# A change to a kernel

A Trainium2 kernel in raw Bass. Each change is traced through the code before it is run; then its result is given, and at the end why.

## The inputs

The reference program's inputs, by name, type and shape:

~~~text
x: float32 [2, 64, 1024]
ctx_4096: float32 [2, 1024, 1024]
L0_xattn_x1_scale: float32 [1]
L0_xattn_x1_zp: float32 [1]
L0_xattn_x2_scale: float32 [1]
L0_xattn_x2_zp: float32 [1]
L0_attn_in_proj_w: float32 [18560, 1024]
L0_attn_conv_w: float32 [10240, 1, 4]
L0_attn_conv_b: float32 [10240]
L0_attn_dt_bias: float32 [128]
L0_attn_A_log: float32 [128]
L0_attn_D: float32 [128]
L0_attn_norm_w: float32 [8192]
L0_attn_out_proj_w: float32 [1024, 8192]
L0_ffn_base_W: float32 [1024, 1024]
L0_ffn_router_W: float32 [8, 1024]
L0_ffn_lora_A: float32 [8, 1024, 16]
L0_ffn_lora_B: float32 [8, 16, 1024]
L1_xattn_W_lin1: float32 [128, 512]
L1_xattn_b_lin1: float32 [128]
L1_xattn_W_lin2: float32 [128, 512]
L1_xattn_b_lin2: float32 [128]
L1_xattn_W_conv1: float32 [64, 128]
L1_xattn_W_conv2: float32 [128, 128]
L1_xattn_W_conv3: float32 [64, 256]
L1_attn_weight: float32 [1024, 1024]
L1_attn_mask: int32 [1024, 1024]
L1_ffn_w12: float32 [2048, 1024]
L1_ffn_b12: float32 [2048]
L1_ffn_w3: float32 [1024, 1024]
L1_ffn_b3: float32 [1024]
~~~

## The kernel

This version passes the check below. Parts that the changes do not touch are left out, as marked.

~~~python
from contextlib import ExitStack
import concourse.bass as bass
from concourse import mybir
F32 = mybir.dt.float32
F16 = mybir.dt.float16
BF16 = mybir.dt.bfloat16
I32 = mybir.dt.int32
ALU = mybir.AluOpType
ACT = mybir.ActivationFunctionType
AX = mybir.AxisListType.X
P = 128
B, L, D = 2, 64, 1024
T = B * L
KC = D // P
HALF = 512
EPS = 1e-5
HOLD = 5
# ... lines 18 to 20 left out
NH, HD, NG, NS, CK = 128, 64, 8, 128, 4
DIN = NH * HD
GH = NH // NG
GB = DIN // NG // P
# ... lines 25 to 28 left out
C = 64
NM = 4
WIN = 10
NHEAD = 4
CH = C // NHEAD
NT = N // P
BITS = 10
def fcopy(ap, dims, offset=0):
    return bass.AP(tensor=ap.tensor, offset=ap.offset + offset, ap=[list(ap.ap[0])] + [list(d) for d in dims])
class Kit:
    def __init__(self, nc, ctx):
        self.nc, self.ctx = nc, ctx
    def sb(self, name, shape, dt, ctx=None):
        return (ctx or self.ctx).enter_context(self.nc.sbuf_tensor(name, shape, dt))
    def sem(self, name):
        return self.ctx.enter_context(self.nc.semaphore(name))
# ... lines 45 to 47 left out
        self.stat, self.std, self.turned, self.copied = k.norm_stat, k.norm_std, k.norm_turned, k.norm_copied
        self.stats = lambda count: 6 * nth + count
# ... lines 50 to 54 left out
def norm_vector(nc, v, k, n):
# ... lines 56 to 60 left out
    for i in range(2):
        cols = slice(i * HALF, (i + 1) * HALF)
        nc.vector.tensor_scalar(k.h[:, cols], k.x[:, cols], k.mv[:, 0:1], k.rstd[:, 0:1], ALU.subtract, ALU.mult).then_inc(n.stat, 1)
def hold_clock(nc, k, bank, count):
    for _ in range(count):
        nc.tensor.matmul(k.ps[:, bank, 0:P], k.ident[:, :], k.ident[:, :], start=True, stop=True)
# ... lines 67 to 71 left out
def norm_tensor(nc, pe, k, n, banks=(0, 1)):
    for i in range(2):
        pe.wait_ge(n.stat, n.stats(5 + i))
        for j in range(4):
            c = 4 * i + j
            mm = nc.tensor.transpose(k.ps[:, banks[i], j * P:(j + 1) * P], k.h[:, c * P:(c + 1) * P], k.ident[:, :])
        mm.then_inc(n.turned, 1)
def norm_copy_scalar(nc, act, k, n, banks=(0, 1)):
    act.wait_ge(n.turned, n.turns(1))
    nc.scalar.copy(k.hT[:, 0:4, :], k.ps[:, banks[0], :].rearrange("p (c t) -> p c t", t=P)).then_inc(n.copied, 1)
def norm_copy_vector(nc, v, k, n, banks=(0, 1)):
# ... lines 83 to 91 stand in the diff
        q1z = k.sb("q1z", [P, B, KC, T], BF16, ctx)
        onesz = k.sb("onesz", [P, B, T], BF16, ctx)
        sc = k.sb("scales", [P, 4], F32, ctx)
        rec = k.sb("rec", [P, 2], F32, ctx)
        off = k.sb("off", [P, 2], F32, ctx)
        s12 = k.sb("s12", [P, 1], F32, ctx)
        rsum = k.sb("rsum", [P, 1], F32, ctx)
        rowb = k.sb("rowb", [P, 2], F32, ctx)
        crow = k.sb("crow", [B * 3 * NT, P], F32, ctx)
        s_x, s_sc, s_co = k.sem("q_x_in"), k.sem("q_scales_in"), k.sem("q_coords_in")
        s_ctx = [k.sem(f"q_ctx_in{i}") for i in range(BUFS)]
        s_const, s_const0 = k.sem("q_const"), k.sem("q_const0")
        s_prm, s_aff, s_clip, s_q2 = k.sem("q_params"), k.sem("q_affine"), k.sem("q_clip"), k.sem("q_q2")
        s_q1, s_q1t, s_q1z = k.sem("q_q1"), k.sem("q_q1t"), k.sem("q_q1z")
        s_mm, s_fin = k.sem("q_mm"), k.sem("q_fin")
        s_ct = k.sem("q_coords_turned")
        n = Norm(k, 0)
        acc = lambda h: k.ps[:, 2 + h, :]
        csum = lambda h: k.ps[:, 4 + h, :]
        block = ctx.enter_context(nc.Block())
        @block.sync
        def _(sp):
# ... lines 114 to 116 left out
            for b in range(B):
                sp.dma_start(crow[b * 3 * NT:(b + 1) * 3 * NT, :],
                             dr["ctx_4096"][b, 0:3, :].rearrange("c (t p) -> (c t) p", p=P)).then_inc(s_co, 16)
            for c in range(CHUNKS):
# ... lines 121 to 130 stand in the diff
        def _(pool):
            nc.gpsimd.memset(k.ident[:, :], 0.0).then_inc(s_const0, 1)
# ... lines 133 to 145 left out
        def _(v):
# ... lines 147 to 161 left out
            v.wait_ge(s_q1, 2)
            nc.vector.tensor_scalar(q1[:, :], q1f, ROUND, ROUND + QMID, ALU.add, ALU.subtract).then_inc(s_q1, 1)
            v.wait_ge(s_q1, 3)
            nc.vector.tensor_reduce(rsum[:, :], q1[:, :], AX, ALU.add).then_inc(s_q1, 1)
# ... lines 166 to 197 stand in the diff
            act.wait_ge(s_const0, 4)
# ... lines 199 to 201 left out
            for c in range(CHUNKS):
                if c == 2:
                    act.wait_ge(s_q1t, 1)
                    act.wait_ge(s_const, 4)
# ... lines 206 to 212 stand in the diff
        def _(pe):
            pe.wait_ge(s_const, 3)
            pe.wait_ge(s_co, 32)
            nc.tensor.transpose(k.ps[:, 7, 0:B * 3 * NT], crow[:, :], k.ident[0:B * 3 * NT, 0:B * 3 * NT]).then_inc(s_ct, 1)
# ... lines 217 to 223 left out
            for c in range(CHUNKS):
                b, k0 = c // (CHUNKS // B), c % (CHUNKS // B) * KPC
                pe.wait_ge(s_q2, c + 1)
                for to, left in ((csum, lambda kc: onesz[:, b, :]), (acc, lambda kc: q1z[:, b, kc, :])):
                    for kc in range(k0, k0 + KPC):
                        first, last = b == 0 and kc == 0, b == B - 1 and kc == KC - 1
                        for h in range(2):
# ... lines 231 to 236 stand in the diff
class SortKeys:
# ... lines 238 to 248 left out
        vec, w = self.nc.vector, self.w
# ... lines 250 to 252 left out
        vec, w, link = self.nc.vector, self.w, self.link
# ... lines 254 to 272 left out
        vec, link = self.nc.vector, self.link
        X = [self.flat(1, i) for i in range(3)]
# ... lines 275 to 287 left out
        vec, w, link = self.nc.vector, self.w, self.link
        X = [self.flat(1, i) for i in range(3)]
# ... lines 290 to 292 left out
        link(vec.scalar_tensor_tensor(out=t1, in0=X[2], scalar=1, in1=X[2], op0=SHR, op1=XOR))
# ... lines 294 to 305 left out
        link(vec.scalar_tensor_tensor(out=key, in0=axis(0), scalar=2, in1=axis(2), op0=SHL, op1=OR))
        link(vec.scalar_tensor_tensor(out=key, in0=axis(1), scalar=1, in1=key, op0=SHL, op1=OR))
        top_bit = 1 << (3 * BITS - 1)
        link(vec.tensor_scalar(w.spread[:, 0:NM * B * NT], w.key[:, :], top_bit, 1, AND, SHL))
        link(vec.scalar_tensor_tensor(out=self.k.keys[:, :].bitcast(I32), in0=w.key[:, :], scalar=top_bit,
                                      in1=w.spread[:, 0:NM * B * NT], op0=XOR, op1=OR))
# ... lines 312 to 315 left out
def stage_mixer(nc, k, dr):
# ... lines 317 to 319 left out
    with ExitStack() as ctx:
        sb = lambda name, shape, dt=F32: k.sb(name, shape, dt, ctx)
        xpad = sb("xpad", [P, GB, B, TP])
        xc = sb("xc", [P, GB, T])
# ... lines 324 to 338 left out
        gstd, grs = sb("group_std", [P, 1]), sb("group_rs", [P, 1])
# ... lines 340 to 349 left out
        w.rows = sb("w_rows", [P, NM * B * NT])
        sem = lambda name: k.sem(f"m_{name}")
# ... lines 352 to 364 left out
        s_var, s_out, s_std, s_rs, s_xup = sem("var"), sem("out"), sem("group_std"), sem("group_rs"), sem("x_updated")
        n = Norm(k, 1)
        keyd = nc.dram_tensor("keys_scratch", [NM * B, N], F32).ap()
        ps = k.ps
# ... lines 369 to 417 left out
        def _(pe):
            norm_tensor(nc, pe, k, n)
            pe.wait_ge(n.copied, n.copies)
            def project(weights, q, blocks):
                bank = q % 2
# ... lines 423 to 435 left out
            nc.tensor.transpose(ps[:, 2, 0:P], dtq[:, :], k.ident[:, :])
            nc.tensor.transpose(ps[:, 2, P:2 * P], dta[:, :], k.ident[:, :]).then_inc(s_dtt, 1)
# ... lines 438 to 445 stand in the diff
                    before_h1(g)
# ... lines 447 to 453 stand in the diff
                if first:
# ... lines 455 to 461 left out
            def group(g, first, final=False):
# ... lines 463 to 495 left out
                for h in range(GH):
                    for b in range(B):
                        rows = slice(b * L, (b + 1) * L)
# ... lines 499 to 505 left out
            with pe.Fori(1, NG - 1) as g:
# ... lines 507 to 514 stand in the diff
            norm_copy_scalar(nc, act, k, n)
# ... lines 516 to 539 left out
            def after_out(g):
                act.wait_ge(s_var, g + 1)
                nc.scalar.activation(gstd[:, :], ps[:, 4, 0:1], ACT.Sqrt, bias=k.eps[:, 0:1], scale=1.0 / (GB * P)).then_inc(s_std, 1)
# ... lines 543 to 576 left out
            group(0, True)
            with act.Fori(1, NG - 1) as g:
                group(g, False)
            group(NG - 1, False, True)
            after_out(NG - 1)
        @block.vector
        def _(v):
            norm_vector(nc, v, k, n)
# ... lines 585 to 636 left out
            def rank(g):
                vec.tensor_copy(kcol[:, :], k.keys[:, bass.ds(g * NT, NT)]).then_inc(s_rk, 1)
                v.wait_ge(s_krow, 16 * (g + 1))
                v.wait_ge(s_rk, 25 * g + 2)
                for t in range(NT):
                    col, u = kcol[:, t:t + 1], t % 2
                    if t >= 2:
                        v.wait_ge(s_rk, 25 * g + 4 + 3 * (t - 2))
                    if t:
                        vec.tensor_scalar(junk[:, u, 0:t * P], krow[:, 0:t * P], col, None, ALU.is_le, ALU.add,
                                          accum_out=racc[:, t, 0:1]).then_inc(s_rk, 1)
                    vec.tensor_scalar(junk[:, u, t * P:N], krow[:, t * P:N], col, None, ALU.is_lt, ALU.add,
                                      accum_out=racc[:, t, 1:2]).then_inc(s_rk, 1)
                    vec.scalar_tensor_tensor(out=junk_eq[:, u, :], in0=krow[:, t * P:(t + 1) * P], scalar=col, in1=tri_s[:, :],
                                             op0=ALU.is_equal, op1=ALU.mult, accum_out=racc[:, t, 2:3]).then_inc(s_rk, 1)
                v.wait_ge(s_rk, 25 * g + 25)
                vec.tensor_reduce(k.rank[:, bass.ds(g * NT, NT)], racc[:, :, :], AX, ALU.add).then_inc(s_rk, 1)
# ... lines 654 to 660 stand in the diff
                v.wait_ge(s_out, 2 * g + 2)
                if not (isinstance(g, int) and g == 0):
# ... lines 663 to 669 stand in the diff
                    v.wait_ge(s_yn, 2 * g)
# ... lines 671 to 684 left out
                    v.wait_ge(s_Y, g)
# ... lines 686 to 701 stand in the diff
                for j in range(GB):
# ... lines 703 to 708 stand in the diff
            with v.Fori(1, NG - 1) as g:
                group(g, False)
# ... lines 711 to 717 stand in the diff
        @block.gpsimd
        def _(pool):
            gp = nc.gpsimd
            gp.memset(tri_le[:, :], 1.0).then_inc(s_const0, 1)
# ... lines 722 to 729 left out
            for b in range(B):
                rows, cols = slice(b * L, (b + 1) * L), slice(b * L, (b + 1) * L)
# ... lines 732 to 739 left out
            def scaled_steps(g, first):
                if first:
                    pool.wait_ge(s_dtc, 2)
                else:
                    pool.wait_ge(s_seg, g)
                gp.tensor_tensor(seg_rhs[:, :, :], fcopy(adt_tok[:, bass.ds(g * GH, GH)], [[1, GH], [0, L]]),
                                 fcopy(tri_le[:, :], [[0, GH], [1, L]]), ALU.mult).then_inc(s_rhs, 1)
            def load_keys(g, first):
                if not first:
                    pool.wait_ge(s_rk, 25 * g + 1)
                    pool.wait_ge(s_msum, g)
                row = keyd[bass.ds(g, 1), :]
                pool.dma_start(krow[:, :], bass.AP(tensor=row.tensor, offset=row.offset, ap=[[0, P], [1, N]])).then_inc(s_krow, 16)
                pool.dma_start(mchunk[:, :], dr["mask_t"][bass.ds(g * P, P), :]).then_inc(s_mch, 16)
            def gated(g, first):
                for h in range(2):
                    pool.wait_ge(s_z, 8 * g + 4 * h + 4)
                    if not first and h == 0:
                        pool.wait_ge(s_ysq, g)
                    half = lambda x: x[:, 4 * h:4 * h + 4, :].rearrange("p j t -> p (j t)")
                    gp.tensor_tensor(half(y), half(z), half(sgate), ALU.mult).then_inc(s_y, 1)
                pool.wait_ge(s_ysq, g + 1)
                for i, n in enumerate((4, 2, 1)):
                    if i:
                        pool.wait_ge(s_sq, 3 * g + i)
                    flat = lambda at: ysq[:, at:at + n, :].rearrange("p j t -> p (j t)")
                    gp.tensor_tensor(flat(0), flat(0), flat(n), ALU.add).then_inc(s_sq, 1)
            pool.wait_ge(s_ext, 2)
            gp.partition_all_reduce(w.allmax[:, :], w.ext[:, :], P, bass.bass_isa.ReduceOp.max).then_inc(s_allmax, 1)
# ... lines 769 to 774 stand in the diff
                pool.dma_start(bass.AP(tensor=keyd.tensor, offset=keyd.offset + q * row, ap=[[P, row], [row * P, 2], [1, row]]),
                               w.rows[q * row:(q + 1) * row, :].rearrange("c (a p) -> c a p", a=2)).then_inc(s_kd, 16)
# ... lines 777 to 783 stand in the diff
            load_keys(NG - 1, False)
            gated(NG - 1, False)
# ... lines 786 to 788 left out
        sb = lambda name, shape, dt=F32: k.sb(name, shape, dt, ctx)
        prob, nmax, esum, ersum = sb("prob", [P, NE]), sb("nmax", [P, 1]), sb("esum", [P, 1]), sb("ersum", [P, 1])
        gt, eq, before = sb("gt", [P, NE, NE]), sb("eq", [P, NE, NE]), sb("before", [P, NE, NE])
        place, wsel = sb("place", [P, NE]), sb("wsel", [P, NE])
        mid, midT = sb("mid", [P, ER]), sb("midT", [P, T])
        sem = lambda name: k.sem(f"e_{name}")
# ... lines 795 to 797 left out
        ps = k.ps
# ... lines 799 to 878 left out
def stage_sparse_linear_and_ffn(nc, k, dr, out):
    MB = D // P
    with ExitStack() as ctx:
        sb = lambda name, shape, dt=F32: k.sb(name, shape, dt, ctx)
# ... lines 883 to 886 left out
        sem = lambda name: k.sem(f"f_{name}")
        s_w12 = [sem(f"w12_in{i}") for i in range(4)]
        s_b, s_c = sem("bias_in"), sem("const")
        s_sp, s_x, s_up, s_gate, s_x4, s_out, s_fin, s_store = (sem(i) for i in ("sparse", "x", "up", "gate", "x4", "out", "fin", "stored"))
        n5, n6 = Norm(k, 4), Norm(k, 5)
        ps = k.ps
# ... lines 893 to 955 left out
        def _(v):
            norm_vector(nc, v, k, n5)
            norm_copy_vector(nc, v, k, n5)
            for c in range(2):
                cols = slice(c * HALF, (c + 1) * HALF)
# ... lines 961 to 972 left out
            for c in range(2):
                cols = slice(c * HALF, (c + 1) * HALF)
                v.wait_ge(s_out, c + 1)
                nc.vector.tensor_tensor(k.x[:, cols], ps[:, 6 + c, :], k.x[:, cols], ALU.add).then_inc(s_fin, 1)
STEP, TRIO = 24, 3
STEPS = -(-N // STEP)
LEAD = WIN // 2
ROWS = TRIO * WIN
COLS = STEP * WIN
LASTN = N - LEAD - (STEPS - 1) * STEP + LEAD
# ... lines 983 to 989 stand in the diff
PHASES = 4
FIRST = 2 * PHASES
# ... lines 992 to 998 stand in the diff
def rank_column(layer, j):
# ... lines 1000 to 1003 left out
class CloudConstants:
    def __init__(self, k):
        self.iota = k.sb("iota", [P, N], F16)
# ... lines 1007 to 1013 stand in the diff
        self.lin_n, self.lin_c = k.sb("lin_n", [P, 2, 2, P], F32), k.sb("lin_c", [P, 2, NM, P], F32)
        self.conv, self.blin = k.sb("conv_t", [P, 2, P], F32), k.sb("b_lin", [P, 2, 1], F32)
        self.filled, self.shaped = k.sem("c_filled"), k.sem("c_shaped")
def cloud_constants(nc, pool, k, c):
    gp = nc.gpsimd
    for whole in (c.X[0], c.X[1], c.PP[0], c.PP[1], c.conv_d, c.blocks, c.f16, c.WC[0], c.WC[1]):
        gp.memset(whole[(slice(None),) * len(whole.shape)], 0.0).then_inc(c.filled, 1)
# ... lines 1021 to 1034 stand in the diff
        for m, cnt, value in ((c.rows_u[half, :].rearrange("p (s i) -> p s i", i=32), 4, 1.0), (c.cols_v[half, :, :], SLOTS, FAR)):
            gp.affine_select(out=m, in_=m, compare_op=ALU.is_ge, fill=0.0, base=0, pattern=[[0, cnt], [1, m.shape[2]]],
                             channel_multiplier=-WIN).then_inc(c.shaped, 1)
            pool.wait_ge(c.shaped, made + 1)
# ... lines 1039 to 1047 left out
    pool.wait_ge(c.shaped, made)
class Cloud:
# ... lines 1050 to 1056 stand in the diff
        self.spl = slots(9, 1).bitcast(F16).rearrange("p (s t c) -> p s t c", s=2, t=NT)
        self.both = sb("f16_both", [P, B, N + STEP], F16)
# ... lines 1059 to 1062 left out
        self.fTr = k.ring[:, 0:4, :]
        self.S = [sb(f"S{u}", [P, 2 * SLOTS, ROWS]) for u in range(2)]
# ... lines 1065 to 1067 left out
        self.PC = [sb(f"P_turned{u}", [P, 2 * SLOTS, 32, 2], F16) for u in range(2)]
        self.XR = [x.rearrange("p (s d) -> p s d", s=SLOTS) for x in (slots(7 + u // 2, 1).bitcast(F16)[:, u % 2 * N:(u % 2 + 1) * N] for u in range(PHASES))]
        self.OT = [sb(f"OT{u}", [P, 2, B, COLS]) for u in range(2)]
# ... lines 1071 to 1077 stand in the diff
        self.f1, self.f2 = k.ring[:, 4, :], k.ring[:, 5:7, :]
        self.lin_n, self.lin_c, self.conv, self.blin = made.lin_n, made.lin_c, made.conv, made.blin
# ... lines 1080 to 1083 left out
def stage_cloud_layer(nc, k, dr, c, layer):
    O = C * layer
    nb = 1 if layer == 1 else B
    with ExitStack() as ctx:
        sem = lambda name: k.sem(f"c{layer}_{name}")
# ... lines 1089 to 1097 stand in the diff
        turned_order = [(half, a) for half in range(2) for a in range(2)]
        (s_X, s_S, s_max, s_sub, s_E, s_den, s_P, s_hi, s_lo, s_turned, s_xt, s_XR, s_PV, s_O, s_H, s_red) = c.step_sems
# ... lines 1100 to 1111 left out
        turns = n.turns if n else lambda count: count
        WC = c.WC[layer - 1]
# ... lines 1114 to 1120 stand in the diff
                body(it, lambda lag, it=it: (it - lag, (it - lag) % PHASES))
            with eng.Fori(FIRST // PHASES, (STEPS - LAST) // PHASES) as four:
# ... lines 1123 to 1128 left out
        after = lambda it, lag: not isinstance(it, int) or it >= lag
        @block.sync
        def _(sp):
            if layer == 1:
                for u in range(2):
                    sp.dma_start(c.PT[u][:, :, :, :, :].rearrange("p q s i w -> p q (s i w)"), fcopy(c.X[u][:, 0, :], [[0, 4], [1, N]])).then_inc(s_zero, 16)
            if layer == 1:
                sp.dma_start(c.conv_2[:, :], dr["conv3_last"]).then_inc(c.conv3_in, 16)
# ... lines 1137 to 1142 stand in the diff
                    for b in range(B):
                        sp.dma_start(c.both[to * C:(to + 1) * C, b, :], c.f16[b * C:(b + 1) * C, :]).then_inc(s_both, 16)
            def place(it, ph):
# ... lines 1146 to 1151 left out
                for q in range(4):
                    quad = slice(32 * q, 32 * q + 32)
                    sp.dma_start(c.PT[u][quad, q], c.PC[u][quad]).then_inc(s_PT[u], 16)
# ... lines 1155 to 1168 stand in the diff
                for a in range(2):
                    nc.tensor.matmul(ps[:, 6, a * O:(a + 1) * O], lin_n[:, a, :], conv[:, 0:O], start=True, stop=True)
                for m in range(NM):
                    nc.tensor.matmul(ps[:, 6, 2 * O:3 * O], lin_c[:, m, :], conv[:, 0:O], start=m == 0, stop=m == NM - 1)
# ... lines 1173 to 1188 stand in the diff
                for at in range(NT):
                    j = i * NT + at
# ... lines 1191 to 1195 left out
                    for pt in range(NT):
                        for s in range(2):
                            mm = nc.tensor.matmul(ps[:, (i + halves[0]) % 2, pt * C:(pt + 1) * C], c.perm[:, perm_buffer(layer, j), pt * P:(pt + 1) * P],
# ... lines 1199 to 1208 stand in the diff
                        g = i // NM * 4 + n_turned
                        if g >= 2:
                            pe.wait_ge(s_sc, sc0 + g - 1)
# ... lines 1212 to 1218 stand in the diff
            else:
                pe.wait_ge(s_both, 16 * 2 * B)
            def scores(it, ph):
# ... lines 1222 to 1226 left out
                X = c.X[ph % 2]
# ... lines 1228 to 1231 left out
                for slot in range(SLOTS):
                    ab, G = slot // 2, slot % 2
                    for q in range(4):
                        at = (G * 4 + q) * 32
# ... lines 1236 to 1240 left out
            def rows(it, ph):
# ... lines 1242 to 1296 left out
            if layer == 2:
                pe.wait_ge(c.conv3_in, 16 * (1 + B))
                pe.wait_ge(s_sub, t0 + STEPS)
                for half in range(2):
                    cols = slice(half * HALF, (half + 1) * HALF)
# ... lines 1302 to 1307 left out
        def _(act):
            sc = nc.scalar
            if layer == 1:
                norm_scalar(nc, act, k, n)
            for made, half in enumerate(halves):
                act.wait_ge(s_turn, turns(made + 1))
# ... lines 1314 to 1334 stand in the diff
                        act.wait_ge(s_st, st0 + g + 1)
                        sc.copy(c.fsT[:, a * B + b, half * HALF:(half + 1) * HALF], ps[:, 2 + g % 2, :]).then_inc(s_sc, 1)
# ... lines 1337 to 1371 left out
        def _(v):
# ... lines 1373 to 1375 left out
            def second_part(at, whole, first, made):
                v.wait_ge(s_spl, spl0 + made)
                vec.scalar_tensor_tensor(out=at, in0=whole, scalar=SCALE, in1=first, op0=ALU.mult, op1=ALU.subtract).then_inc(s_wc, 1)
            def weights():
                v.wait_ge(s_wp, wp0 + 1)
                for b in range(B):
                    at = b * C if layer == 1 else 0
                    vec.tensor_copy(c.WN[:, :, b, at:at + O], ps[:, 6, 0:2 * O].rearrange("p (a o) -> p a o", a=2)).then_inc(s_wc, 1)
                vec.tensor_copy(c.cb[:, :], ps[:, 6, 3 * P:3 * P + 1]).then_inc(s_wc, 1)
# ... lines 1385 to 1396 stand in the diff
                        vec.tensor_copy(WC[rows, :, b * C:(b + 1) * C], c.wparts[rows, :, 0:O]).then_inc(s_wc, 1)
                    else:
                        vec.tensor_copy(WC[rows, 0:2 - b, :], c.wparts[rows, b:3:2, 0:O]).then_inc(s_wc, 1)
            for made, half in enumerate(halves):
                second_part(c.spl[:, 1, 4 * half:4 * half + 4, :], ps[:, half, :].rearrange("p (c t) -> p c t", t=P),
                            c.spl[:, 0, 4 * half:4 * half + 4, :], made + 1)
            for j in range(PERMS, PRODUCTS):
# ... lines 1404 to 1411 stand in the diff
                    v.wait_ge(s_sum, 1)
# ... lines 1413 to 1422 left out
            def reduce(it, ph):
# ... lines 1424 to 1427 left out
                cols = LASTN * WIN if last else COLS
# ... lines 1429 to 1495 left out
        def _(pool):
# ... lines 1497 to 1503 stand in the diff
                    ab = a * B + b
                    ins = gp.tensor_tensor(fcopy(c.X[0][:, ab, :], [[B * STEP // TRIO * 32, count], [32, STEP // TRIO], [WIN, TRIO], [1, WIN]]),
# ... lines 1506 to 1508 left out
            def differences(it, ph):
# ... lines 1510 to 1525 left out
                if last:
                    gp.memset(c.X[u][:, :, LASTN // TRIO * 32 + LASTN % TRIO * WIN:], 0.0)
                    for i in range(cnt * TRIO, LASTN):
                        at = i // TRIO * 32 + i % TRIO * WIN
# ... lines 1530 to 1558 left out
        sb = lambda name, shape, dt=F32: k.sb(name, shape, dt, ctx)
        res = c.fsg[:, 0:NT // 2, :].rearrange("p t d -> p (t d)")
        stats, mv, std, rs = sb("o_stats", [P, 2, 6]), sb("o_mv", [P, 2]), sb("o_std", [P, 1]), sb("o_rs", [P, 1])
        sem = lambda name: k.sem(f"o_{name}")
        s_h, s_st, s_std, s_x = (sem(i) for i in ("h", "stat", "std", "x"))
        ps = k.ps
# ... lines 1565 to 1631 left out
    for layer, perm in ((1, (2, 0, 3, 1)), (2, (1, 3, 0, 2))):
# ... lines 1633 to 1648 left out
        k.ident = k.sb("ident", [P, P], F32)
# ... lines 1650 to 1659 left out
        k.rank = k.sb("rank", [P, NM * B * NT], F32)
        k.msum = k.sb("msum", [P, KC * 32], F32)
        k.ring_in = [k.sem(f"ring_in{i}") for i in range(6)]
        k.norm_stat, k.norm_std, k.norm_turned, k.norm_copied = (k.sem(f"norm_{i}") for i in ("stat", "std", "turned", "copied"))
        k.moe_in = k.sem("moe_in")
        k.coord_ready = k.sem("coord_ready")
        k.ps = ctx.enter_context(nc.psum_tensor("ps", [P, 8, HALF], F32))
        k.lin_in, k.wt_in, k.w3_in = k.sem("lin_in"), k.sem("wt_in"), k.sem("w3_in")
        k.cloud = CloudConstants(k)
        k.ring, k.wt = k.sb("ring", [P, 16, D], F32), k.sb("wt", [P, KC, D], F32)
        k.perm = k.ring[:, 16 - PERMS // 2:16, :].rearrange("p a n -> p (a n)").bitcast(F16).rearrange("p (u n) -> p u n", n=N)
# ... lines 1671 to 1675 left out
def kernel(**inputs):
# ... lines 1677 to 1681 left out
    dr = {n: nc.dram_tensor(f"in_{n}", a.shape, mybir.dt.from_np(a.dtype), kind="ExternalInput").ap() for n, a in arrays.items()}
# ... lines 1683 to 1686 left out
~~~

## The check

Each version is built for the chip and then run in the instruction-level simulator with its race detector on. The run must end, and the outputs must be finite and agree with the reference within bounds. A version can fail by a data race, a semaphore race, a deadlock, NaN or inf, wrong values, a read of memory that it has not written, or a refusal by the build. The simulator fills memory that was never written with NaN and refuses most reads of bytes that still belong to an earlier tile.

## Change 1, to the kernel above

~~~diff
--- before.py
+++ after.py
@@ -83,9 +83,10 @@
     v.wait_ge(n.turned, n.turns(2))
     nc.vector.tensor_copy(k.hT[:, 4:8, :], k.ps[:, banks[1], :].rearrange("p (c t) -> p c t", t=P)).then_inc(n.copied, 1)
 def stage_quantised_product(nc, k, dr):
-    CHUNKS, BUFS, KPC = 8, 4, 2
+    CHUNKS, BUFS, KPC = 8, 8, 2
     with ExitStack() as ctx:
-        cbuf = k.sb("ctx_chunks", [P, BUFS, KPC, D], F32, ctx)
+        early = k.sb("ctx_chunks", [P, BUFS // 2, KPC, D], F32, ctx)
+        cbuf = [early[:, i] for i in range(BUFS // 2)] + [k.ring[:, 8 + KPC * i:8 + KPC * (i + 1), :] for i in range(BUFS // 2)]
         q2 = k.sb("q2", [P, B, KC, D], BF16, ctx)
         q1f, tsum = k.wt[:, 1, :], k.wt[:, 2, :]
         q1 = k.sb("q1", [P, D], BF16, ctx)
@@ -121,10 +122,12 @@
                 if c >= BUFS:
                     sp.wait_ge(s_q2, c - BUFS + 1)
                 b, kc = c // (CHUNKS // B), c % (CHUNKS // B) * KPC
-                sp.dma_start(cbuf[:, c % BUFS], dr["ctx_4096"][b, kc * P:(kc + KPC) * P, :]
+                sp.dma_start(cbuf[c % BUFS], dr["ctx_4096"][b, kc * P:(kc + KPC) * P, :]
                              .rearrange("(k p) n -> p k n", p=P)).then_inc(s_ctx[c % BUFS], 16)
             sp.dma_start(k.wt[:, 0, :], dr["w_in"][144]).then_inc(k.ring_in[4], 16)
             for j in range(4):
+                if j >= 2:
+                    sp.wait_ge(s_q2, CHUNKS // 2 + 2 * (j - 1))
                 sp.dma_start(k.ring[:, 4 * j:4 * j + 4, :],
                              dr["w_in"][128 + 4 * j:132 + 4 * j].rearrange("j p c -> p j c")).then_inc(k.ring_in[j], 16)
         @block.gpsimd
@@ -166,32 +169,34 @@
             nc.vector.tensor_scalar(rowb[:, 0:1], off[:, 0:1], float(D), None, ALU.mult).then_inc(s_q1, 1)
             v.wait_ge(s_q1, 5)
             nc.vector.tensor_scalar(rowb[:, 1:2], rowb[:, 0:1], rsum[:, 0:1], off[:, 1:2], ALU.add, ALU.mult).then_inc(s_q1, 1)
+            nc.vector.tensor_tensor(off[:, 0:1], off[:, 0:1], s12[:, :], ALU.mult).then_inc(s_q1, 1)
+            v.wait_ge(s_q1, 7)
+            nc.vector.tensor_tensor(rowb[:, 0:1], rowb[:, 1:2], s12[:, :], ALU.mult).then_inc(s_q1, 1)
+            v.wait_ge(s_q1, 8)
+            nc.vector.tensor_scalar(k.x[:, :], k.x[:, :], rowb[:, 0:1], None, ALU.add).then_inc(s_q1, 1)
             v.wait_ge(s_ct, 1)
             nc.vector.tensor_copy(k.coord[:, :], k.ps[:, 7, 0:B * 3 * NT]).then_inc(k.coord_ready, 1)
             for c in range(CHUNKS):
                 b, kc = c // (CHUNKS // B), c % (CHUNKS // B) * KPC
-                buf = cbuf[:, c % BUFS]
+                buf = cbuf[c % BUFS]
                 v.wait_ge(s_aff, c + 1)
                 nc.vector.tensor_scalar(buf, buf, 0.0, QMAX, ALU.max, ALU.min).then_inc(s_clip, 1)
                 v.wait_ge(s_clip, c + 1)
                 nc.vector.tensor_scalar(q2[:, b, kc:kc + KPC, :], buf, ROUND, ROUND + QMID, ALU.add, ALU.subtract).then_inc(s_q2, 1)
             v.wait_ge(s_mm, 1)
-            v.wait_ge(s_q1, 6)
+            v.wait_ge(s_q1, 9)
             for h in range(2):
                 cols = slice(h * HALF, (h + 1) * HALF)
-                nc.vector.tensor_scalar(tsum[:, cols], csum(h), off[:, 0:1], rowb[:, 1:2], ALU.mult, ALU.add).then_inc(s_fin, 1)
+                nc.vector.scalar_tensor_tensor(out=tsum[:, cols], in0=csum(h), scalar=off[:, 0:1], in1=k.x[:, cols],
+                                               op0=ALU.mult, op1=ALU.add).then_inc(s_fin, 1)
             v.wait_ge(s_mm, 2)
             for h in range(2):
                 cols = slice(h * HALF, (h + 1) * HALF)
                 v.wait_ge(s_fin, h + 1)
-                nc.vector.tensor_tensor(tsum[:, cols], acc(h), tsum[:, cols], ALU.add).then_inc(s_fin, 1)
-            for h in range(2):
-                cols = slice(h * HALF, (h + 1) * HALF)
-                v.wait_ge(s_fin, h + 3)
-                nc.vector.scalar_tensor_tensor(out=k.x[:, cols], in0=tsum[:, cols], scalar=s12[:, 0:1], in1=k.x[:, cols],
+                nc.vector.scalar_tensor_tensor(out=k.x[:, cols], in0=acc(h), scalar=s12[:, 0:1], in1=tsum[:, cols],
                                                op0=ALU.mult, op1=ALU.add).then_inc(s_fin, 1)
             for h in range(2):
-                v.wait_ge(s_fin, h + 5)
+                v.wait_ge(s_fin, h + 3)
                 norm_statistics(nc, k, Norm(k, 1), h)
         @block.scalar
         def _(act):
@@ -206,7 +211,7 @@
                     turned = k.ps[:, 6, :].bitcast(BF16).rearrange("p (c t) -> p c t", t=T)
                     for b in range(B):
                         nc.scalar.copy(q1z[:, b, :, b * L:(b + 1) * L], turned[:, :, b * L:(b + 1) * L]).then_inc(s_q1z, 1)
-                buf = cbuf[:, c % BUFS]
+                buf = cbuf[c % BUFS]
                 act.wait_ge(s_ctx[c % BUFS], 16 * (c // BUFS + 1))
                 nc.scalar.activation(buf, buf, ACT.Identity, bias=sc[:, 3:4], scale=rec[:, 1:2]).then_inc(s_aff, 1)
         @block.tensor
@@ -231,6 +236,7 @@
                             mm = nc.tensor.matmul(to(h), left(kc), q2[:, b, kc, h * HALF:(h + 1) * HALF], start=first, stop=last)
                     if c == CHUNKS - 1:
                         mm.then_inc(s_mm, 1)
+            hold_clock(nc, k, 0, 8 * HOLD)
 KEY_STEPS = 10 + 7 + (BITS - 1) * (3 * 3 + 2 * 4) + 2 + 8 + 8 + 2 + 2 + 1
 SHL, SAR, SHR = ALU.logical_shift_left, ALU.arith_shift_right, ALU.logical_shift_right
 AND, OR, XOR = ALU.bitwise_and, ALU.bitwise_or, ALU.bitwise_xor
@@ -438,8 +444,8 @@
             def variance(g):
                 pe.wait_ge(s_sq, 3 * g + 3)
                 nc.tensor.matmul(ps[:, 4, 0:1], ysq[:, 0, :], ones[:, :], start=True, stop=True).then_inc(s_var, 1)
-            def out_projection(g, h, rows, before_h1=variance):
-                if h == 0:
+            def out_projection(g, h, rows, before_h1=variance, bank=6):
+                if h == 0 and bank == 6:
                     pe.wait_ge(s_xup, 2 * g)
                 pe.wait_ge(s_yn, 2 * g + h + 1)
                 if h and before_h1:
@@ -447,7 +453,7 @@
                 pe.wait_ge(k.ring_in[4 + h], 16 * (g + 2 - h))
                 for j in range(4 * h, 4 * h + 4):
                     for c in range(2):
-                        mm = nc.tensor.matmul(ps[:, 6 + c, :], rows[:, j, :], k.wt[:, j, c * HALF:(c + 1) * HALF],
+                        mm = nc.tensor.matmul(ps[:, bank + c, :], rows[:, j, :], k.wt[:, j, c * HALF:(c + 1) * HALF],
                                               start=j == 0, stop=j == GB - 1)
                 mm.then_inc(s_out, 1)
             def segments(g, first):
@@ -507,8 +513,8 @@
                 group(g, False)
             group(NG - 1, False, True)
             for h in range(2):
-                out_projection(NG - 1, h, xc)
-            hold_clock(nc, k, 0, 2 * HOLD)
+                out_projection(NG - 1, h, xc, bank=0)
+            hold_clock(nc, k, 2, 2 * HOLD)
         @block.scalar
         def _(act):
             norm_scalar(nc, act, k, n)
@@ -654,7 +660,7 @@
                 v.wait_ge(s_mch, 16 * (g + 1))
                 vec.tensor_reduce(k.msum[:, bass.ds(g * 32, 32)], mchunk[:, :].rearrange("p (b c) -> p b c", c=32), AX,
                                   ALU.add).then_inc(s_msum, 1)
-            def after_out(g, first=False):
+            def after_out(g, bank=6):
                 v.wait_ge(s_std, g + 1)
                 vec.reciprocal(grs[:, :], gstd[:, :]).then_inc(s_rs, 1)
                 v.wait_ge(s_rs, g + 1)
@@ -663,7 +669,7 @@
                     v.wait_ge(s_xup, 2 * g)
                 for c in range(2):
                     cols = slice(c * HALF, (c + 1) * HALF)
-                    vec.scalar_tensor_tensor(out=k.x[:, cols], in0=ps[:, 6 + c, :], scalar=grs[:, 0:1], in1=k.x[:, cols],
+                    vec.scalar_tensor_tensor(out=k.x[:, cols], in0=ps[:, bank + c, :], scalar=grs[:, 0:1], in1=k.x[:, cols],
                                              op0=ALU.mult, op1=ALU.add).then_inc(s_xup, 1)
             def group(g, first, final=False):
                 if not first:
@@ -686,16 +692,13 @@
                 vec.tensor_tensor(MT[:, :, :], decay[:, :, :], fcopy(gm[:, bass.ds(g, 1), :], [[0, GH], [1, L]]), ALU.mult).then_inc(s_M, 1)
                 if first:
                     keys.transform(range(BITS - 4, BITS - 6, -1))
-                if final:
+                if not first:
                     rank(g - 1)
                 for h in range(2):
                     v.wait_ge(s_xT, 2 * g + h + 1)
                     vec.tensor_tensor(xs[:, h * HALF:(h + 1) * HALF].rearrange("p (a d) -> p a d", d=HD),
                                       ps[:, 2 + h, :].rearrange("p (a d) -> p a d", d=HD),
                                       fcopy(dt_tok[:, bass.ds(g * GH + 8 * h, 8)], [[1, 8], [0, HD]]), ALU.mult).then_inc(s_xs, 1)
-                if not first and not final:
-                    rank(g - 1)
-                    after_out(g - 1)
                 v.wait_ge(s_Y, g + 1)
                 if not first:
                     v.wait_ge(s_y, 2 * g)
@@ -703,6 +706,8 @@
                     by_batch = lambda x: x[:, j, :].rearrange("p (b l) -> p b l", b=B)
                     vec.scalar_tensor_tensor(out=by_batch(z), in0=by_batch(xsil), scalar=parg[:, j, CK + 1:CK + 2],
                                              in1=ps[:, 4:6, j * L:(j + 1) * L], op0=ALU.mult, op1=ALU.add).then_inc(s_z, 1)
+                if not first and not final:
+                    after_out(g - 1)
             group(0, True)
             keys.transform(range(BITS - 6, 0, -1))
             keys.finish()
@@ -711,7 +716,7 @@
             group(NG - 1, False, True)
             rank(NG - 1)
             after_out(NG - 2)
-            after_out(NG - 1)
+            after_out(NG - 1, 0)
             for half in range(2):
                 v.wait_ge(s_xup, 2 * NG - 1 + half)
                 norm_statistics(nc, k, Norm(k, 2), half)
@@ -769,6 +774,7 @@
             scaled_steps(0, True)
             scaled_steps(1, False)
             gated(0, True)
+            scaled_steps(2, False)
             pool.wait_ge(s_key, KEY_STEPS)
             row = P // 4
             for q in range(4):
@@ -777,7 +783,9 @@
             pool.wait_ge(s_kd, 64)
             load_keys(0, True)
             cloud_constants(nc, pool, k, k.cloud)
-            with pool.Fori(1, NG - 1) as g:
+            gated(1, False)
+            load_keys(1, False)
+            with pool.Fori(2, NG - 1) as g:
                 scaled_steps(g + 1, False)
                 gated(g, False)
                 load_keys(g, False)
@@ -983,7 +991,6 @@
 REG = LASTN - LEAD
 SLOTS = 2 * B * 2
 FAR = -2.0 ** 100
-CENTRES_AFTER = (2, 3, 4, 5)
 S_BANK, XT_BANK, O_BANK, H_BANK = 0, (2, 7), 3, 5
 PERMS = 10
 PRODUCTS = NM * B * NT
@@ -992,7 +999,7 @@
 LAST = 3
 TURN_LAG, PV_LAG, LINEAR_LAG, REDUCE_LAG = 2, 4, 5, 6
 SCALE = 256.0
-PARTS_AND_WEIGHTS = 3 + B + 1 + 5 + B
+PARTS_AND_WEIGHTS = 2 + B + 1 + 5 + B
 def sort_order(layer, j):
     j = j if layer == 1 else PRODUCTS - 1 - j
     return j // (NM * NT), j // NT % NM, j % NT
@@ -1007,7 +1014,6 @@
         self.X = [k.sb(f"X{u}", [P, 4, STEP // TRIO * 32], F16) for u in range(2)]
         self.PP = [k.sb(f"PP{u}", [P, 2 * SLOTS, 32, 2], F16) for u in range(2)]
         self.rows_u, self.cols_v = k.sb("mask_rows", [P, P], BF16), k.sb("mask_cols", [P, SLOTS, ROWS], BF16)
-        self.sel = k.sb("repeats", [P, 4, P], F16)
         self.conv_d, self.blocks = k.sb("conv3_diagonal", [P, 2, P], F32), k.sb("blocks", [P, P], F32)
         self.f16 = k.sb("f16", [P, N + STEP], F16)
         self.WC = [k.sb("WC1", [P, 3, P], BF16), k.sb("WC2", [P, 2, P], BF16)]
@@ -1021,14 +1027,10 @@
     gp.memset(c.rows_u[:, :], 1.0).then_inc(c.filled, 1)
     gp.memset(c.cols_v[:, :, :], -FAR).then_inc(c.filled, 1)
     gp.iota(c.iota[:, :], [[1, N]], base=0, channel_multiplier=0, allow_small_or_imprecise_dtypes=True).then_inc(c.filled, 1)
-    for a in range(2):
-        for b in range(B):
-            at = b * C + a * 2 * CH
-            gp.tensor_copy(c.sel[:, a * B + b, :].rearrange("p (r m c) -> p r m c", r=2, m=NM), fcopy(k.ident[:, at:], [[CH, 2], [0, NM], [1, CH]])).then_inc(c.filled, 1)
-    pool.wait_ge(c.filled, 16)
+    pool.wait_ge(c.filled, 12)
     for q in range(4):
         gp.memset(c.blocks[32 * q:32 * q + 32, 32 * q:32 * q + 32], 1.0).then_inc(c.filled, 1)
-    pool.wait_ge(c.filled, 20)
+    pool.wait_ge(c.filled, 16)
     made = 0
     for r in range(2):
         half = slice(r * C, (r + 1) * C)
@@ -1050,7 +1052,7 @@
     def __init__(self, k, ctx):
         sb = lambda name, shape, dt=F32: k.sb(name, shape, dt, ctx)
         made = k.cloud
-        self.iota, self.X, self.PP, self.rows_u, self.cols_v, self.sel = made.iota, made.X, made.PP, made.rows_u, made.cols_v, made.sel
+        self.iota, self.X, self.PP, self.rows_u, self.cols_v = made.iota, made.X, made.PP, made.rows_u, made.cols_v
         self.conv_d, self.blocks, self.f16, self.WC = made.conv_d, made.blocks, made.f16, made.WC
         slots = lambda first, count: k.ring[:, first:first + count, :].rearrange("p a n -> p (a n)")
         self.perm = k.perm
@@ -1071,7 +1073,7 @@
         self.step_sems = [k.sem(f"c_{i}") for i in ("X", "scores", "max", "shifted", "exp", "den", "P", "P_high", "P_low", "P_turned",
                                                     "X_turned", "X_rows", "PV", "O", "H", "reduced")]
         self.placed = [k.sem(f"c_P_placed{u}") for u in range(2)]
-        self.order_sems = [k.sem(f"c_{i}") for i in ("split", "f16", "weight_products", "parts_and_weights", "centre_turned", "centre_copied", "perm",
+        self.order_sems = [k.sem(f"c_{i}") for i in ("split", "f16", "weight_products", "parts_and_weights", "centre_copied", "perm",
                                                      "ordered", "rows", "sorted_turned", "sorted_copied", "windows")]
         self.stats = sb("stats", [P, B, STEPS, 6])
         self.mvb, self.stdb, self.rsb, self.shift, self.cb = sb("mvb", [P, B, 2]), sb("stdb", [P, B]), sb("rsb", [P, B]), sb("shift", [P, B]), sb("cb", [P, 1])
@@ -1089,9 +1091,9 @@
         if layer == 1:
             s_zero = sem("placed_zeros")
         s_turn = k.norm_turned if layer == 1 else sem("turned")
-        s_spl, s_f16, s_wp, s_wc, s_ct, s_cc, s_perm, s_ord, s_row, s_st, s_sc, s_fs = c.order_sems
-        spl0, f160, wp0, wc0, ct0, cc0, perm0, ord0, row0, st0, sc0, fs0 = ((layer - 1) * i for i in (
-            3, 2, 1, PARTS_AND_WEIGHTS, 8, 8, PRODUCTS - PERMS, PRODUCTS, B * NM, 8, 8, 2 * LEAD))
+        s_spl, s_f16, s_wp, s_wc, s_cc, s_perm, s_ord, s_row, s_st, s_sc, s_fs = c.order_sems
+        spl0, f160, wp0, wc0, cc0, perm0, ord0, row0, st0, sc0, fs0 = ((layer - 1) * i for i in (
+            2, 2, 1, PARTS_AND_WEIGHTS, 16 * B * NHEAD * NM, PRODUCTS - PERMS, PRODUCTS, B * NM, 8, 8, 2 * LEAD))
         order = [sort_order(layer, j)[:2] for j in range(0, PRODUCTS, NT)]
         halves = (0, 1) if layer == 1 else (1, 0)
         batches = (order[0][0], order[-1][0])
@@ -1114,7 +1116,6 @@
         src = k.h if layer == 1 else c.f1
         ps = k.ps
         xt = [ps[:, bank, :].bitcast(F16) for bank in XT_BANK]
-        parts = [c.PC[u][:, :, :, :].rearrange("p s i w -> p (s i w)") for u in range(2)]
         block = ctx.enter_context(nc.Block())
         def walk(eng, body):
             for it in range(FIRST):
@@ -1137,6 +1138,14 @@
                 for b in range(B):
                     rows = slice(b * C, (b + 1) * C)
                     sp.dma_start(c.conv_d[rows, :, rows], dr["conv3_diag"]).then_inc(c.conv3_in, 16)
+            if layer == 1:
+                sp.wait_ge(n.stat, n.stats(6))
+            for a in range(2):
+                for b in range(B):
+                    for r in range(2):
+                        for m in range(NM):
+                            at, to = b * C + (a * 2 + r) * CH, r * C + m * CH
+                            sp.dma_start(c.fTr[to:to + CH, a * B + b, :], src[at:at + CH, :]).then_inc(s_cc, 16)
             if layer == 2:
                 sp.wait_ge(s_f16, f160 + 2)
                 for to in range(2):
@@ -1155,14 +1164,7 @@
             walk(sp, lambda it, lagged: place(*lagged(0)))
         @block.tensor
         def _(pe):
-            hold_clock(nc, k, 7, HOLD)
-            if layer == 1:
-                norm_tensor(nc, pe, k, n)
-            else:
-                for i in halves:
-                    for j in range(4):
-                        mm = nc.tensor.transpose(ps[:, i, j * P:(j + 1) * P], src[:, (4 * i + j) * P:(4 * i + j + 1) * P], k.ident[:, :])
-                    mm.then_inc(s_turn, 1)
+            hold_clock(nc, k, 5, HOLD)
             def weight_products():
                 pe.wait_ge(k.lin_in, 128)
                 lin_n, lin_c, conv, blin = (x[:, layer - 1] for x in (c.lin_n, c.lin_c, c.conv, c.blin))
@@ -1173,16 +1175,15 @@
                 nc.tensor.matmul(ps[:, 6, 3 * P:3 * P + 1], conv[:, :], blin[:, :], start=True, stop=True).then_inc(s_wp, 1)
                 if layer == 1:
                     nc.tensor.matmul(ps[:, 7, 0:KC * 32], c.blocks[:, :], k.msum[:, :], start=True, stop=True).then_inc(s_sum, 1)
-            def centres(ab):
-                pe.wait_ge(s_wc, wc0 + 3)
-                for half in range(2):
-                    g = 2 * ab + half
-                    if g >= 2:
-                        pe.wait_ge(s_cc, cc0 + g - 1)
-                    for s in range(2):
-                        mm = nc.tensor.matmul(ps[:, 4 + half, :], c.sel[:, ab, :], parts[s][:, half * HALF:(half + 1) * HALF], start=s == 0, stop=s == 1)
-                    mm.then_inc(s_ct, 1)
-            hold_clock(nc, k, 7, 2 * HOLD)
+            weight_products()
+            if layer == 1:
+                norm_tensor(nc, pe, k, n)
+            else:
+                for i in halves:
+                    for j in range(4):
+                        mm = nc.tensor.transpose(ps[:, i, j * P:(j + 1) * P], src[:, (4 * i + j) * P:(4 * i + j + 1) * P], k.ident[:, :])
+                    mm.then_inc(s_turn, 1)
+            hold_clock(nc, k, 5, 2 * HOLD)
             for i, (b, m) in enumerate(order):
                 if i >= 2:
                     pe.wait_ge(s_row, row0 + i - 1)
@@ -1199,10 +1200,6 @@
                                                   c.spl[:, s, t, b * C:(b + 1) * C], start=at + pt + s == 0,
                                                   stop=at == NT - 1 and pt == NT - 1 and s == 1)
                     mm.then_inc(s_ord, 1)
-                if i == 0:
-                    weight_products()
-                if i in CENTRES_AFTER:
-                    centres(CENTRES_AFTER.index(i))
                 if i % NM == NM - 1:
                     pe.wait_ge(s_row, row0 + i + 1)
                     for n_turned, (half, a) in enumerate(turned_order):
@@ -1212,7 +1209,6 @@
                         for j in range(4):
                             mm = nc.tensor.transpose(ps[:, 2 + g % 2, j * P:(j + 1) * P], c.fsg[:, 4 * half + j, a * P:(a + 1) * P], k.ident[:, :])
                         mm.then_inc(s_st, 1)
-            pe.wait_ge(s_cc, cc0 + 8)
             pe.wait_ge(s_wc, wc0 + PARTS_AND_WEIGHTS)
             if layer == 1:
                 pe.wait_ge(s_f16, f160 + 2)
@@ -1314,21 +1310,14 @@
                 sc.mul(c.spl[:, 0, 4 * half:4 * half + 4, :], ps[:, half, :].rearrange("p (c t) -> p c t", t=P), SCALE).then_inc(s_spl, 1)
             if n:
                 act.wait_ge(n.stat, n.stats(6))
-            sc.mul(parts[0], src[:, :], SCALE).then_inc(s_spl, 1)
             sc.copy(c.f16[:, 0:N], src[:, :]).then_inc(s_f16, 1)
             sc.copy(c.f16[:, N:N + LEAD], src[:, 0:LEAD]).then_inc(s_f16, 1)
-            def centres(ab):
-                for half in range(2):
-                    act.wait_ge(s_ct, ct0 + 2 * ab + half + 1)
-                    sc.mul(c.fTr[:, ab, half * HALF:(half + 1) * HALF], ps[:, 4 + half, :], 1 / SCALE).then_inc(s_cc, 1)
             for i, (b, m) in enumerate(order):
                 act.wait_ge(s_ord, ord0 + NT * (i + 1))
                 if i == NM:
                     act.wait_ge(s_st, st0 + 4)
                 sc.mul(fcopy(c.fsg[:, :, m * CH:], [[2 * P, NT], [C, NHEAD], [1, CH]]),
                        ps[:, (i + halves[0]) % 2, :].rearrange("p (t h c) -> p t h c", t=NT, h=NHEAD), 1 / SCALE).then_inc(s_row, 1)
-                if i in CENTRES_AFTER:
-                    centres(CENTRES_AFTER.index(i))
                 if i % NM == NM - 1:
                     for n_turned, (half, a) in enumerate(turned_order):
                         g = i // NM * 4 + n_turned
@@ -1385,12 +1374,12 @@
                 rest = ps[:, 6, 2 * O:3 * O]
                 for s in range(3):
                     if s:
-                        v.wait_ge(s_wc, wc0 + 3 + B + 2 * s)
+                        v.wait_ge(s_wc, wc0 + 2 + B + 2 * s)
                         vec.tensor_tensor(c.wrest[:, 0:O], rest, c.wparts[:, s - 1, 0:O], ALU.subtract).then_inc(s_wc, 1)
                         rest = c.wrest[:, 0:O]
-                        v.wait_ge(s_wc, wc0 + 4 + B + 2 * s)
+                        v.wait_ge(s_wc, wc0 + 3 + B + 2 * s)
                     vec.tensor_copy(c.wparts[:, s, 0:O], rest).then_inc(s_wc, 1)
-                v.wait_ge(s_wc, wc0 + 3 + B + 1 + 5)
+                v.wait_ge(s_wc, wc0 + 2 + B + 1 + 5)
                 for b in range(B):
                     rows = slice(b * C, (b + 1) * C)
                     if layer == 1:
@@ -1404,8 +1393,6 @@
                 v.wait_ge(s_ord, ord0 + j - PERMS + 1)
                 at = rank_column(layer, j)
                 vec.tensor_scalar(c.perm[:, perm_buffer(layer, j), :], c.iota[:, :], k.rank[:, at:at + 1], None, ALU.is_equal).then_inc(s_perm, 1)
-                if j == PERMS:
-                    second_part(parts[1], src[:, :], parts[0], 3)
                 if j == 3 * NT:
                     weights()
                 if layer == 1 and j == 4 * NT:
@@ -1497,7 +1484,7 @@
             gp = nc.gpsimd
             if layer == 1:
                 pool.wait_ge(s_zero, 32)
-            pool.wait_ge(s_cc, cc0 + 8)
+            pool.wait_ge(s_cc, cc0 + 16 * B * NHEAD * NM)
             def first_differences():
                 for landed, a, count, b in ((4, 0, 2, batches[0]), (5, 0, 1, batches[1]), (6, 1, 1, batches[1])):
                     pool.wait_ge(s_sc, sc0 + landed)
~~~

### Trace

1. The hunks in order.
- Quantised product: `BUFS` 4→8. Four buffers stay in `early`; four are ring slots 8..15. The `w_in` loads for j=2,3 now wait on `s_q2`.
- Vector: `off`, `rowb` and `k.x` are pre-scaled, `s_q1` reaches 9, and `s_fin` ends at 4 before the statistics.
- PE: `hold_clock` on bank 0.
- Mixer PE: `out_projection` takes `bank`. The last call uses banks 0,1 and skips the `s_xup` wait; the hold moves to bank 2.
- Mixer vector: `after_out` takes `bank`. `rank(g-1)` moves before xs, and `after_out(g-1)` after the z loop.
- Mixer pool: `scaled_steps(2)` moves up, g=1 is peeled, the loop starts at 2.
- Cloud: `sel`, `parts`, `centres` and `s_ct` go. 32 DMAs fill `fTr` on `s_cc`. `weight_products` moves first, and counts drop by one.

2. Chunk buffers. Chunk 4+i goes to ring slots 8+2i and 9+2i. Does the weight load overwrite a live chunk? j=2 writes slots 8..11 and waits `s_q2` >= 4+2=6, so chunks 4 and 5 are consumed. j=3 writes 12..15 and waits for 8. `s_q2` is attached to the last reader of `buf`, so this closes. `c >= BUFS` never holds for c=0..7, and each chunk has its own `s_ctx[c]` waited at 16. `early` is 4·2·1024·4 bytes, the old size. The added semaphores net out at four chunk semaphores less `s_ct`; the kernel total cannot be formed because declarations are left out.

3. Pre-scaling. The counts are 3 (q1), 4 (rsum), 5 (rowb0), 6 (rowb1), 7 (off0·s12), 8 (rowb1·s12), 9 (x). Is `off[:, 0:1]` still being read when it is overwritten? Its reader is increment 5, waited before increment 6 issues. Increment 6 reads only `off[:, 1:2]`, `rowb` and `rsum`. Increment 8 waits for 7, and x waits for 8. The wait that covers `s12` lies in left-out lines 147 to 161.

The final sum is x + s12·rowb1 + s12·off0·csum + s12·acc, which equals the old formula. The first `scalar_tensor_tensor` has one PSUM input and one SBUF input, which the Trainium skill's PSUM page allows. The second writes `k.x` columns that fin h read; `v.wait_ge(s_fin, h + 1)` closes that. The statistics wait for h+3, which is the count of the matching x write.

4. Hold in bank 0. The printed uses in this stage are banks 2,3 (acc), 4,5 (csum), 6 and 7. The next user, `norm_tensor`, writes bank 0 from the same PE. No printed reader of bank 0 collides.

5. Pool prologue. NG is 8. Scaled steps run 0,1,2, then g+1 for g=2..6 gives 3..7, so none is lost or repeated. Gated runs 0, 1, 2..6, 7, and keys follow the same set. Could `scaled_steps(2)` waiting `s_seg` >= 2 block the key stores for ever? It needs segments(1), whose input `scaled_steps(1)` is already issued. Vector needs the keys only in rank(0), which follows MT(1), and MT(1) already consumes segments(1). No printed cycle appears.

6. Rank moved. `rank(g-1)` copies kcol (count 25(g-1)+1). That releases pool's `load_keys(g-1)`, which stands after `gated(g-1)`. `gated(g-1)` needs z of the group before, already made. For g=3: z(2) is made in vector group 2, gated(2) runs, vector group 3 copies kcol, `load_keys(2)` issues, rank(2) proceeds. No deadlock.

7. `after_out` moved behind z, middle groups. The shared scratch is `gstd`: scalar writes it in `act.wait_ge(s_var, g + 1)` / `activation(gstd...)`, and vector reads it in `vec.reciprocal(grs[:, :], gstd[:, :])`. Formerly z(g) followed `after_out(g-1)` in vector order. Now z(g) can feed gated(g) first. Can the write for g overtake the read for g-1? For a variance taken as `before_h1` in `out_projection(g)`, PE has already passed `pe.wait_ge(s_xup, 2 * g)` at h=0. `s_xup` 2g comes from operations behind `v.wait_ge(s_rs, g)`, so the reciprocal for g-1 has completed. That closes the middle groups so far as this call form is used; the loop calls are left out.

8. The last group. `out_projection(NG - 1, h, xc, bank=0)` has g=7. With `if h == 0 and bank == 6`, the wait for `s_xup` >= 14 is skipped. The remaining waits are `s_yn` >= 15 and 16, the ring loads, and in `variance(7)` `s_sq` >= 24.

The vector tail is group(7) with no `after_out` inside, then `rank(7)`, then `after_out(6)`, then `after_out(7)`. The read of `gstd` for group 6 therefore stands behind all of rank(7).

Does anything hold `s_var` = 8 until that read? `s_sq` 24 needs `gated(7)` on pool. That follows `load_keys(7)`, which needs only `s_rk` >= 176, the first instruction of rank(7), and `s_msum` >= 7. `gated(7)` then needs `s_z` >= 64, made in group(7), and `s_ysq`. None of these is `s_xup`, `s_rs` or anything after rank(7). `s_var` can thus reach 8 while vector still works through rank(7)'s 23 scans.

Scalar then runs its tail `after_out(NG - 1)`, whose printed body waits only for `s_var` and overwrites `gstd`. Vector later reaches `v.wait_ge(s_std, 7)`, already met, and reads the same 128×1 words. No printed increment runs from that reciprocal to the scalar write. Scalar's group body (543 to 576) is left out and could hold another wait, but the printed `after_out` does not.

9. Size of the window. rank(7) has 23 scans, including spans up to 1024, before `after_out(6)`. `gated(7)` is two half multiplies and three adds. The overwrite is likely to come first in time, so group 6 would also be scaled by group 7's deviation. The missing order is what the race detector meets first.

10. Banks 0,1 and 2 in the tail. Projections use `bank = q % 2`. `gated` reads `sgate` after `s_z` alone, so scalar's gate evacuations must already be ordered before it; `s_yn` comes later still. `scalar_tensor_tensor` reads `bank + c` with bank 0 for group 7, matching PE. Vector reads banks 2,3 for xs before Y(7), and the hold comes after `s_yn` 16. These close on printed lines apart from unseen evacuations.

11. Cloud. 2·2·2·4 = 32 DMAs give 512 = 16·B·NHEAD·NM, which is pool's wait. Source rows b·64+(2a+r)·16 reproduce the old selection, and layer 1 waits `n.stats(6)` for `k.h`. Fills are 9+3=12, then 16. `wparts` waits 2+B+2=6: two seconds, two WN, cb and one part. `spl0`=2 matches two scalar and two vector pieces. `weight_products` writes banks 6 and 7 while the hold uses 5.

12. Forecast. The strongest fault is `gstd` in the mixer's last group: skipping `s_xup` removes the only printed path from vector's reciprocal of group 6 to scalar's write for group 7. A data race is expected, with wrong values behind it. The doubt is an unseen scalar wait.

Verdict before the run: it fails with a data race (chance of passing: 20 in 100).

### Result

The version failed with a data race.

~~~text
RaceCondition: Single-core race (core 0)
READ(group_std) without proper synchronization with prior op WRITE(group_std) which is Activation instruction #181, but this READ is only synchronized with Activation instructions through #171.
Prior Instruction I-1508 : ACT Activation wait:S[m_var]>=8 out=[dt.float32@group_std_set:[[1, 128], [1, 1]]] in=[dt.float32@ps_set+2048:[[4096, 128], [1, 1]], dt.float32@eps_set:[[1, 128], [1, 1]], 0.0009765625, 0] func=ActivationFunctionType.Sqrt  update:S[m_group_std]++1
Current Instruction I-2434 : DVE Reciprocal wait:S[m_group_std]>=7 out=[dt.float32@group_rs_set:[[1, 128], [1, 1]]] in=[dt.float32@group_std_set:[[1, 128], [1, 1]]]  update:S[m_group_rs]++1
~~~

## Trying a fix

Step 8 found this fault: I-1508 (`m_var` >= 8) is scalar's `gstd` write for group 7, and I-2434 (`m_group_std` >= 7) reads for group 6. Waiting on `s_xup` >= 14 in scalar's tail also protects `grs`, and keeps PE's early projection.

~~~diff
--- before.py
+++ after.py
@@ -585,4 +585,5 @@
                 group(g, False)
             group(NG - 1, False, True)
+            act.wait_ge(s_xup, 2 * (NG - 1))
             after_out(NG - 1)
         @block.vector
~~~

Group 6's second `s_xup` increment stands behind its reciprocal and both reads of `grs`, so the scalar write for group 7 now follows them. Vector's `after_out(NG - 2)` needs only `s_std` 7 and `s_out` 14, both produced earlier, so no cycle appears. Group 7's increments of `s_xup` follow the new wait through `s_std` 8. No space or count changes. The risk is a second fault in the later cloud stage, which the first run did not reach. Chance of passing: 77 in 100.

The patched version passed the check.

The pass confirms that scalar's wait closes the race and that the check finds no later fault; the patched version was not run on a chip. The patch cures the fault, giving up the last Sqrt's overlap with `rank(7)` and group 6's update. A second column for `gstd` and one for `grs` are another place, untried. The try's "needs only `s_std` 7 and `s_out` 14" is false: `after_out(6)` also waits for `s_rs` 7 and `s_xup` 12, behind `rank(7)`. None of these waits for scalar's tail, so there is still no cycle. That `s_std` 7 and `s_out` 14 are produced earlier rested on left-out lines of scalar's and PE's group bodies; the pass bears it out in the simulator.

## Why change 1 failed

The architecture page of the Trainium skill says engines synchronise only through semaphores, so a buffer's next write on one engine needs a semaphore path from its last read on another. Before the change, PE's wait on `s_xup` ahead of `variance(7)` supplied that path for `gstd`. It also put the rewrite of `grs`, which in the printed lines vector alone writes and reads, behind its last reads. A chip could scale group 6 by group 7's deviation (not run).

The trace in hindsight. The cause was reached in step 8; step 7 shows what protects the middle groups. Steps 6 and 8 misplace a count. `rank` makes 25 increments of `s_rk`, yet waits for 25g+25 before its last one, so one increment precedes `rank(0)`. The value 176 is therefore the end of `rank(6)`, not "the first instruction of rank(7)", and `load_keys(g-1)` is released by the end of `rank(g-2)`, not by the `kcol` copy of `rank(g-1)`. Neither slip changes the verdict, since `rank(6)` runs inside `group(7)`.

Step 10's "after `s_z` alone" is too strong: in half 0 of group 7 `gated` also waits for `s_ysq` >= 7. Step 1's "pre-scaled" does not fit `k.x`, to which the scaled `rowb` term is added, as the sum in step 3 has it. Step 9's "likely to come first in time" is a guess about timing; the message shows the write was recorded before the read. Step 8's open doubt, that scalar's left-out group body "could hold another wait", is settled: nothing ordered the pair. Steps 3, 4, 7 and 10 rested in part on left-out lines (the `s12` wait, bank 0 readers, loop calls, gate evacuations); the patched version leaves those parts in place and passes, so in the simulator they hold.

To carry over. When a wait is dropped, as here because a projection moves to fresh PSUM banks, list every other buffer that the same wait protected further down the chain, here the single `gstd` and `grs`, and look for another path from its last reader to its next writer.
